# Rescheduling of weight staging, bias staging and step order across the engines of the two-layer routed-adapter pipeline

A Trainium2 kernel in raw Bass, reviewed for correctness before it was run.

## The reference

~~~python
import numpy as np
import jax
import jax.numpy as jnp
def _softmax(x, axis=-1):
    return jax.nn.softmax(x, axis=axis)
def _gelu(x):
    return jax.nn.gelu(x, approximate=True)
def _silu(x):
    return jax.nn.silu(x)
def _sigmoid(x):
    return jax.nn.sigmoid(x)
def _layernorm(x, axis=-1, eps=1e-05):
    m = jnp.mean(x, axis=axis, keepdims=True)
    v = jnp.var(x, axis=axis, keepdims=True)
    return (x - m) / jnp.sqrt(v + eps)
def _scatter_add(tgt, idx, src, axis=0):
    return tgt.at[idx].add(src)
def _segment_sum(src, seg, n):
    return jax.ops.segment_sum(src, seg, n)
kernel_name = 'mk_cond_seq_d2_seqx_r2_ed7e4c'
def setup_inputs(seed: int=0):
    np.random.seed(seed)
    _w = jnp.asarray
    def _rec_inputs():
        import jax
        import jax.numpy as jnp
        _rk = jax.random.key(seed)
        x = -1.528e-05 + 0.9999 * jax.random.normal(jax.random.fold_in(_rk, 1), (128, 128, 1024), jnp.float32)
        _lenS = 128 - jax.random.randint(jax.random.fold_in(_rk, 7), (128,), 0, max(1, 128 // 4) + 1, jnp.int32)
        _lenS2 = 128 - jax.random.randint(jax.random.fold_in(_rk, 8), (128,), 0, max(1, 128 // 4) + 1, jnp.int32)
        itok_B_1_2 = jax.random.randint(jax.random.fold_in(_rk, 11), (128,), 1, 3, jnp.int32)
        return (x, itok_B_1_2)
    x, itok_B_1_2 = _rec_inputs()
    def _L0_cond_setup():
        import jax, jax.numpy as jnp
        import numpy as np
        H = 1024
        K = 512
        R = 3
        B = 8
        S = 1024
        LN_EPS = 1e-05
        key = jax.random.key(seed)
        ks = jax.random.split(key, 8)
        sd_d = 1.0 / np.sqrt(H)
        sd_u = 1.0 / np.sqrt(K)
        return {'role': jax.random.randint(ks[0], (B,), 0, R), 'hidden_states': jax.random.normal(ks[1], (B, S, H), dtype=jnp.float32), 'W_down': jax.random.uniform(ks[2], (R, H, K), jnp.float32, -sd_d, sd_d), 'b_down': jax.random.uniform(ks[3], (R, K), jnp.float32, -sd_d, sd_d), 'W_up': jax.random.uniform(ks[4], (R, K, H), jnp.float32, -sd_u, sd_u), 'b_up': jax.random.uniform(ks[5], (R, H), jnp.float32, -sd_u, sd_u), 'gamma': jnp.ones((R, H), jnp.float32), 'beta': jnp.zeros((R, H), jnp.float32)}
    _L0_cond_all = _L0_cond_setup()
    _L0_cond_in = {k: v for k, v in _L0_cond_all.items() if k in ('W_down', 'b_down', 'W_up', 'b_up', 'gamma', 'beta')}
    del _L0_cond_all
    def _L1_cond_setup():
        import jax, jax.numpy as jnp
        import numpy as np
        B, S, H = (8, 1024, 1024)
        BN = 512
        E = 3
        LN_EPS = 1e-05
        key = jax.random.key(seed)
        ks = jax.random.split(key, 8)
        stream = jax.random.randint(ks[0], (B,), 0, E, dtype=jnp.int32)
        hidden_states = jax.random.normal(ks[1], (B, S, H), dtype=jnp.float32)
        W_down = jax.random.normal(ks[2], (E, H, BN), dtype=jnp.float32) * 0.02
        b_down = jnp.zeros((E, BN), dtype=jnp.float32)
        W_up = jax.random.normal(ks[3], (E, BN, H), dtype=jnp.float32) * 0.02
        b_up = jnp.zeros((E, H), dtype=jnp.float32)
        ln_w = jnp.ones((E, H), dtype=jnp.float32)
        ln_b = jnp.zeros((E, H), dtype=jnp.float32)
        return {'stream': stream, 'hidden_states': hidden_states, 'W_down': W_down, 'b_down': b_down, 'W_up': W_up, 'b_up': b_up, 'ln_w': ln_w, 'ln_b': ln_b}
    _L1_cond_all = _L1_cond_setup()
    _L1_cond_in = {k: v for k, v in _L1_cond_all.items() if k in ('W_down', 'b_down', 'W_up', 'b_up', 'ln_w', 'ln_b')}
    del _L1_cond_all
    return {'x': x, 'itok_B_1_2': itok_B_1_2, 'L0_cond_W_down': _L0_cond_in['W_down'], 'L0_cond_b_down': _L0_cond_in['b_down'], 'L0_cond_W_up': _L0_cond_in['W_up'], 'L0_cond_b_up': _L0_cond_in['b_up'], 'L0_cond_gamma': _L0_cond_in['gamma'], 'L0_cond_beta': _L0_cond_in['beta'], 'L1_cond_W_down': _L1_cond_in['W_down'], 'L1_cond_b_down': _L1_cond_in['b_down'], 'L1_cond_W_up': _L1_cond_in['W_up'], 'L1_cond_b_up': _L1_cond_in['b_up'], 'L1_cond_ln_w': _L1_cond_in['ln_w'], 'L1_cond_ln_b': _L1_cond_in['ln_b']}
def reference(x, itok_B_1_2, L0_cond_W_down, L0_cond_b_down, L0_cond_W_up, L0_cond_b_up, L0_cond_gamma, L0_cond_beta, L1_cond_W_down, L1_cond_b_down, L1_cond_W_up, L1_cond_b_up, L1_cond_ln_w, L1_cond_ln_b):
    import jax
    import jax.numpy as jnp
    def _L0_cond_ref(role, hidden_states, W_down, b_down, W_up, b_up, gamma, beta):
        import jax, jax.numpy as jnp
        import numpy as np
        H = 1024
        K = 512
        R = 3
        B = 8
        S = 1024
        LN_EPS = 1e-05
        h = jnp.einsum('bsh,bhk->bsk', hidden_states, W_down[role]) + b_down[role][:, None, :]
        h = jax.nn.gelu(h, approximate=False)
        u = jnp.einsum('bsk,bkh->bsh', h, W_up[role]) + b_up[role][:, None, :]
        y = hidden_states + u
        mean = jnp.mean(y, axis=-1, keepdims=True)
        var = jnp.mean(jnp.square(y - mean), axis=-1, keepdims=True)
        yn = (y - mean) * jax.lax.rsqrt(var + LN_EPS)
        return yn * gamma[role][:, None, :] + beta[role][:, None, :]
    def _L1_cond_ref(stream, hidden_states, W_down, b_down, W_up, b_up, ln_w, ln_b):
        import jax, jax.numpy as jnp
        import numpy as np
        B, S, H = (8, 1024, 1024)
        BN = 512
        E = 3
        LN_EPS = 1e-05
        Wd = W_down[stream]
        bd = b_down[stream]
        Wu = W_up[stream]
        bu = b_up[stream]
        g = ln_w[stream]
        b = ln_b[stream]
        residual = hidden_states
        h = jnp.einsum('bsh,bhk->bsk', hidden_states, Wd) + bd[:, None, :]
        h = jax.nn.gelu(h, approximate=False)
        h = jnp.einsum('bsk,bkh->bsh', h, Wu) + bu[:, None, :]
        h = residual + h
        mean = jnp.mean(h, axis=-1, keepdims=True)
        var = jnp.mean(jnp.square(h - mean), axis=-1, keepdims=True)
        h = (h - mean) * jax.lax.rsqrt(var + LN_EPS)
        return h * g[:, None, :] + b[:, None, :]
    x = _L0_cond_ref(itok_B_1_2, x, L0_cond_W_down, L0_cond_b_down, L0_cond_W_up, L0_cond_b_up, L0_cond_gamma, L0_cond_beta)
    x = _L1_cond_ref(itok_B_1_2, x, L1_cond_W_down, L1_cond_b_down, L1_cond_W_up, L1_cond_b_up, L1_cond_ln_w, L1_cond_ln_b)
    return x
_drawn_inputs = setup_inputs
def setup_inputs(seed=0):
    import zlib
    import numpy as np
    out = dict(_drawn_inputs(seed))
    spreads = {'L0_cond_gamma': (1.0, 0.2),
     'L0_cond_beta': (0.0, 0.1),
     'L1_cond_b_down': (0.0, 0.308),
     'L1_cond_b_up': (0.0, 0.1),
     'L1_cond_ln_w': (1.0, 0.2),
     'L1_cond_ln_b': (0.0, 0.1)}
    factors = {'L0_cond_b_down': 8.0}
    for name, (base, spread) in spreads.items():
        noise = np.random.default_rng([zlib.crc32(name.encode()), seed]).standard_normal(out[name].shape)
        drawn = base * np.exp(spread * noise) if base else spread * noise
        out[name] = jnp.asarray(drawn.astype(out[name].dtype))
    for name, factor in factors.items():
        out[name] = (out[name] * factor).astype(out[name].dtype)
    return out
~~~

## The kernel before

This version passed the check below.

~~~python
import concourse.bass as bass
import numpy as np
from concourse import mybir
from contextlib import ExitStack
NB = 128
H = 1024
K = 512
NP = NB // 2 + 1
NSLOT = 2 * NP
NPH = 2 * NP
XB = 6
M = 6
EPS = 1e-5
class Pair:
    def __init__(self, c, j=None):
        self.c, self.j = c, j
    def __add__(self, d):
        return Pair(self.c + d, self.j)
    def exists(self):
        return self.j is not None or 0 <= self.c < NPH
    def first(self):
        return self.j is None and self.c == 0
    def layer(self):
        return int(self.c >= NP)
    def times(self, per, plus=0):
        n = per * self.c + plus
        return n if self.j is None else self.j * (per * M) + n
    def slot(self, e):
        return 2 * (self.c % (XB // 2)) + e
    def lap(self, n):
        k = self.c // n + 1
        return k if self.j is None else self.j * (M // n) + k
def routed_adapters(nc, x, xB, itok, Wd, bd, Wu, bu, ga, be, out):
    fp32 = mybir.dt.float32
    fp32r = mybir.dt.float32r
    i32 = mybir.dt.int32
    ALU = mybir.AluOpType
    ACT = mybir.ActivationFunctionType
    ctx = ExitStack()
    with ctx:
        def sb(name, shape, dt=fp32):
            return ctx.enter_context(nc.sbuf_tensor(name, shape, dt))
        def pb(name, shape):
            return ctx.enter_context(nc.psum_tensor(name, shape, fp32))
        def sem(name):
            return ctx.enter_context(nc.semaphore(name))
        wdh = sb("wdh", [128, 8, K], fp32r)
        wdl = sb("wdl", [128, 8, K], fp32r)
        wuh = sb("wuh", [128, 7, 2, K], fp32r)
        wul = sb("wul", [128, 7, 2, K], fp32r)
        rwd = sb("rwd", [128, 2, 2, K])
        rwu = sb("rwu", [128, 2, 2, 2, K])
        cbd = sb("cbd", [128, K])
        cbu = sb("cbu", [128, H])
        cgb = sb("cgb", [128, 2, H])
        xt = sb("xt", [128, XB, H])
        xq = sb("xq", [128, 2, 4, 256])
        xh = sb("xh", [128, 2, H], fp32r)
        xl = sb("xl", [128, 2, H], fp32r)
        hg = sb("hg", [128, 2, K])
        hq = sb("hq", [128, 2, 4, 128])
        hT = sb("hT", [128, 2, K])
        cs = sb("cs", [128, 4, 256])
        hh = sb("hh", [128, 7, 256], fp32r)
        hl = sb("hl", [128, 7, 256], fp32r)
        ys = sb("ys", [128, 2, 4])
        nmean = sb("nmean", [128, 4])
        ssq = sb("ssq", [128, 2, 2, 2])
        var = sb("var", [128, 4])
        rstd = sb("rstd", [128, 4])
        mhalf = sb("mhalf", [128, 1])
        rooth = sb("rooth", [128, 1])
        jf = sb("jf", [128, 1])
        ct = sb("ct", [128, 8])
        ci = sb("ci", [128, 2], i32)
        c_ord = sb("c_ord", [1, NSLOT], i32)
        c_q = sb("c_q", [1, NPH], i32)
        c_new = sb("c_new", [1, NPH], i32)
        rf, tf, kf = (xt[:, 0, (NB + 1) * n:(NB + 1) * (n + 1)] for n in range(3))
        less, z0, z1 = (xt[:, 1, NB * n:NB * (n + 1)] for n in range(3))
        m0, m1, oneh = (xt[:, 2, NSLOT * n:NSLOT * (n + 1)] for n in range(3))
        pD = [pb("pD0", [128, K]), pb("pD1", [128, K])]
        bX = [pb("bX0", [128, K]), pb("bX1", [128, K])]
        bZ = pb("bZ", [128, K])
        xT = pb("xT", [128, H])
        pC = pb("pC", [128, K])
        junk = pC
        zero = xt[:, 3, :]
        it = xt[:, 4, 0:NB + 1].bitcast(i32)
        io = xt[:, 5, 0:NSLOT + 1].bitcast(i32)
        htok = nc.dram_tensor("htok", [2, 128, K], fp32).ap()
        mid = nc.dram_tensor("mid", [NSLOT, 128, H], fp32).ap()
        s_it, s_io, s_id, s_p, s_oh, s_pc, s_ctl = (sem(n) for n in (
            "s_it", "s_io", "s_id", "s_p", "s_oh", "s_pc", "s_ctl"))
        s_rd = [sem(f"s_rd{k}") for k in range(2)]
        s_ru = sem("s_ru")
        f_rd = sem("f_rd")
        f_ru = sem("f_ru")
        s_bd = sem("s_bd")
        s_bu = sem("s_bu")
        s_gb = sem("s_gb")
        s_cb = sem("s_cb")
        s_cg = sem("s_cg")
        s_seen = sem("s_seen")
        s_alone = sem("s_alone")
        s_zero = sem("s_zero")
        s_bits = sem("s_bits")
        s_wdh = sem("s_wdh")
        s_wdl = sem("s_wdl")
        s_wd = [sem(f"s_wd{k}") for k in range(2)]
        s_wuh = sem("s_wuh")
        s_wul = sem("s_wul")
        s_wu = [sem(f"s_wu{k}") for k in range(3)]
        s_sub = sem("s_sub")
        s_xq = [sem(f"s_xq{k}") for k in range(2)]
        s_x = [sem(f"s_x{k}") for k in range(XB)]
        s_st = [sem(f"s_st{k}") for k in range(XB)]
        s_T = sem("s_T")
        s_xh = sem("s_xh")
        s_xl = sem("s_xl")
        s_sd = sem("s_sd")
        s_Da = sem("s_Da")
        s_Db = sem("s_Db")
        s_hg = sem("s_hg")
        s_hs = [sem(f"s_hs{k}") for k in range(2)]
        s_hq = [sem(f"s_hq{k}") for k in range(2)]
        s_H = sem("s_H")
        s_S = sem("s_S")
        s_hh = sem("s_hh")
        s_hl = sem("s_hl")
        s_sx = sem("s_sx")
        s_sz = sem("s_sz")
        s_P = sem("s_P")
        s_v = sem("s_v")
        s_nm = sem("s_nm")
        s_sq = sem("s_sq")
        s_var = sem("s_var")
        s_rs = sem("s_rs")
        s_n = sem("s_n")
        s_z = sem("s_z")
        s_o = sem("s_o")
        def count(eng, s, p, per, plus):
            if p.exists():
                eng.wait_ge(s, p.times(per, plus))
        def steps(eng, body, low, high):
            for c in range(low, M):
                body(Pair(c))
            turns = (NP - 2 - M) // M
            with eng.Fori(0, turns) as j:
                for m in range(M):
                    body(Pair(M + m, j))
            mid_low, mid_high = M + M * turns, NP + 5
            for c in range(mid_low, mid_high):
                body(Pair(c))
            turns = (NPH - 2 - mid_high) // M
            with eng.Fori(0, turns) as j:
                for m in range(M):
                    body(Pair(mid_high + m, j))
            for c in range(mid_high + M * turns, high):
                body(Pair(c))
        def plain_steps(eng, body, low, high):
            for c in range(low, M):
                body(Pair(c))
            turns = (NPH - M) // M
            with eng.Fori(0, turns) as j:
                for m in range(M):
                    body(Pair(M + m, j))
            for c in range(M + M * turns, high):
                body(Pair(c))
        def blocks_landed(eng, p, e):
            if p.layer() == 0:
                eng.wait_ge(s_xq[e], p.times(16, 16))
            else:
                eng.wait_ge(s_xq[e], p.times(64, 64 - 48 * NP))
        def turned(eng, p, e):
            eng.wait_ge(s_T, p.times(2, e + 1 - 2 * NP))
        def new_phase(eng, p):
            return eng.value_load(c_new[0:1, bass.ds(p.times(1), 1)], min_val=0, max_val=1)
        def when_new(eng, p, do):
            if p.first():
                do(p)
            elif p.exists():
                with eng.If(new_phase(eng, p) == 1):
                    do(p)
        class Phases:
            def __init__(self, eng, name):
                self.eng = eng
                self.reg = eng.alloc_register(name)
                eng.reg_mov(self.reg, 0)
            def next(self):
                before = self.eng.snap(self.reg)
                self.eng.reg_add(self.reg, self.reg, 1)
                return before
        b11, b12, b21, b22 = (rwu[:, g, :, n, :] for g in range(2) for n in range(2))
        block = ctx.enter_context(nc.Block())
        @block.sync
        def _(eng):
            eng.dma_start(it[:, 0:NB], itok.rearrange("(a n) -> a n", a=1).broadcast_to([128, NB])).then_inc(s_it, 16)
            eng.dma_start(it[:, NB:NB + 1], itok.rearrange("(n a) -> n a", a=1)).then_inc(s_it, 16)
            eng.wait_ge(s_ctl, 1)
            pd1 = Phases(eng, "sp_pd1")
            pd2 = Phases(eng, "sp_pd2")
            pu = Phases(eng, "sp_pu")
            def adapter(p):
                return bass.ds(eng.value_load(c_q[0:1, bass.ds(p.times(1), 1)], min_val=0, max_val=5), 1)
            def item(p, e):
                s = p.times(2, e - 2 * NP * p.layer())
                return eng.value_load(c_ord[0:1, bass.ds(s, 1)], min_val=0, max_val=NB - 1)
            def quarter(row, c, q):
                eng.wait_ge(f_rd, c * 4 + (q + 1))
                for a in range(4):
                    r = 256 * a + 64 * q
                    eng.dma_start(rwd[32 * a:32 * a + 32, q % 2, :, :],
                                  Wd[row, r:r + 64, :].rearrange("a (k i) n -> (a i) k n", i=32))\
                       .then_inc(s_rd[q % 2], 16)
            def first_weights(p):
                row, c = adapter(p), pd1.next()
                quarter(row, c, 0)
                quarter(row, c, 1)
                count(eng, s_sd, p + -1, 2, 2)
                eng.dma_start(cbd[:, :], bd[row, :].broadcast_to([128, K])).then_inc(s_bd, 16)
            def down_rest(p):
                row, c = adapter(p), pd2.next()
                quarter(row, c, 2)
                quarter(row, c, 3)
            def up_weights(p):
                row, c = adapter(p), pu.next()
                eng.wait_ge(f_ru, c + 1)
                for g in range(2):
                    for a in range(4):
                        r = 128 * a + 64 * g
                        eng.dma_start(rwu[32 * a:32 * a + 32, g, :, :, :].rearrange("p c n k -> p c (n k)"),
                                      Wu[row, r:r + 64, :].rearrange("a (k i) n -> (a i) k n", i=32)).then_inc(s_ru, 16)
            def load_blocks(p, e):
                if not p.exists():
                    return
                if p.layer() == 0:
                    o = item(p, e)
                    count(eng, s_xl, p + -1, 2, e + 1)
                    eng.dma_start(xq[:, e, :, :].rearrange("p b n -> p (b n)"),
                                  xB[bass.ds(o, 1), :, :].rearrange("a p n -> (a p) n")).then_inc(s_xq[e], 16)
                else:
                    o = p.times(2, e - 2 * NP)
                    if (p + -1).layer() == 0:
                        count(eng, s_xl, p + -1, 2, e + 1)
                    else:
                        turned(eng, p + -1, e)
                    for a in range(4):
                        eng.dma_start(xq[32 * a:32 * a + 32, e, :, :],
                                      mid[bass.ds(o, 1), :, 256 * a:256 * a + 256]
                                      .rearrange("a (b j) n -> (a j) b n", j=32)).then_inc(s_xq[e], 16)
            def load_rows(p, e):
                if p.exists():
                    k = p.slot(e)
                    o = item(p, e) if p.layer() == 0 else p.times(2, e - 2 * NP)
                    if (p + -3).exists():
                        eng.wait_ge(s_st[k], (p + -3).lap(3) * 16)
                    eng.dma_start(xt[:, k, :], (x if p.layer() == 0 else mid)[bass.ds(o, 1), :, :]
                                  .rearrange("a p n -> (a p) n")).then_inc(s_x[k], 16)
            def store(p, e):
                if p.exists():
                    k = p.slot(e)
                    o = p.times(2, e) if p.layer() == 0 else item(p, e)
                    if p.layer() == 1 and e == 1:
                        eng.wait_ge(s_st[p.slot(0)], p.lap(3) * 16)
                        eng.sem_inc(s_alone, 1)
                    if p.layer() == 1 and e == 0 and p.j is None and p.c == NPH - 1:
                        eng.wait_ge(s_st[(p + -1).slot(1)], (p + -1).lap(3) * 16)
                    count(eng, s_o, p, 2, e + 1)
                    eng.dma_start((mid if p.layer() == 0 else out)[bass.ds(o, 1), :, :].rearrange("a p n -> (a p) n"),
                                  xt[:, k, :]).then_inc(s_st[k], 16)
            def store_h(p, e):
                if p.exists():
                    if (p + -1).exists():
                        eng.wait_ge(s_hq[e], (p + -1).times(64, 64))
                        eng.sem_inc(s_alone, 1)
                    count(eng, s_hg, p, 2, e + 1)
                    eng.dma_start(htok[e, :, :], hg[:, e, :]).then_inc(s_hs[e], 16)
            def load_h(p, e):
                if p.exists():
                    count(eng, s_H, p + -1, 2, e + 1)
                    eng.sem_inc(s_alone, 1)
                    eng.wait_ge(s_hs[e], p.times(16, 16))
                    for a in range(4):
                        eng.dma_start(hq[32 * a:32 * a + 32, e, :, :],
                                      htok[e, :, 128 * a:128 * a + 128].rearrange("(b j) n -> j b n", j=32))\
                           .then_inc(s_hq[e], 16)
            load_blocks(Pair(0), 0)
            first_weights(Pair(0))
            def step(i):
                v, w, z = i + -1, i + -2, i + -4
                load_h(v, 0)
                store_h(v, 1)
                load_blocks(i + 1, 1)
                load_h(v, 1)
                if not (i + 1).first():
                    when_new(eng, i + 1, first_weights)
                load_rows(w, 0)
                load_rows(w, 1)
                when_new(eng, v, up_weights)
                store(z, 0)
                store_h(i, 0)
                load_blocks(i + 2, 0)
                store(z, 1)
                when_new(eng, i + 1, down_rest)
            steps(eng, step, -1, NPH + 4)
            for k in range(XB):
                p = Pair(NPH - 3 + k // 2)
                eng.wait_ge(s_st[p.slot(k % 2)], p.lap(3) * 16)
        @block.gpsimd
        def _(eng):
            eng.iota(io[:, 0:NSLOT], pattern=[[1, NSLOT]], base=0, channel_multiplier=0).then_inc(s_io, 1)
            eng.iota(io[:, NSLOT:NSLOT + 1], pattern=[[1, 1]], base=0, channel_multiplier=1).then_inc(s_io, 1)
            eng.memset(mhalf[:, :], -0.5).then_inc(s_id, 1)
            eng.memset(rooth[:, :], float(H) ** 0.5).then_inc(s_id, 1)
            eng.memset(zero[:, :], 0.0).then_inc(s_zero, 1)
            eng.wait_ge(s_id, 2)
            eng.wait_ge(s_ctl, 1)
            pg = Phases(eng, "pl_gb")
            pt = Phases(eng, "pl_t1")
            pf = Phases(eng, "pl_tf")
            def adapter(p):
                return bass.ds(eng.value_load(c_q[0:1, bass.ds(p.times(1), 1)], min_val=0, max_val=5), 1)
            def take_bu(p):
                count(eng, s_sx, p + -1, 1, 1)
                eng.dma_start(cbu[:, :], bu[adapter(p), :].broadcast_to([128, H])).then_inc(s_bu, 16)
                c = pt.next()
                eng.wait_ge(s_ru, c * 128 + 128)
                eng.tensor_tensor(b12, b12, b11, ALU.subtract).then_inc(s_sub, 1)
                eng.wait_ge(s_bu, c * 16 + 16)
                eng.tensor_tensor(cbu[:, K:H], cbu[:, K:H], cbu[:, 0:K], ALU.subtract)
            def factors(p):
                c = pf.next()
                eng.wait_ge(s_wul, c * 7 + 2)
                eng.tensor_tensor(b12, b22, b12, ALU.subtract).then_inc(s_sub, 1)
                eng.wait_ge(s_sub, c * 4 + 2)
                eng.tensor_tensor(b11, b12, b11, ALU.subtract).then_inc(s_sub, 1)
            def take_gb(p):
                row = adapter(p)
                count(eng, s_o, p + -1, 2, 2)
                eng.dma_start(cgb[:, 0, :], ga[row, :].broadcast_to([128, H])).then_inc(s_gb, 16)
                eng.dma_start(cgb[:, 1, :], be[row, :].broadcast_to([128, H])).then_inc(s_gb, 16)
                eng.wait_ge(s_gb, pg.next() * 32 + 32)
                eng.tensor_tensor(cgb[:, 0, :], cgb[:, 0, :], rooth[:, 0:1].broadcast_to([128, H]), ALU.mult)
            def norm(p):
                if p.exists():
                    n = 2 * (p.c % 2)
                    count(eng, s_var, p, 1, 1)
                    eng.tensor_tensor(rstd[:, n:n + 2], var[:, n:n + 2], mhalf[:, 0:1].broadcast_to([128, 2]), ALU.pow)\
                       .then_inc(s_rs, 1)
            def shift(p, e):
                if p.exists():
                    k = p.slot(e)
                    count(eng, s_z, p, 2, e + 1)
                    eng.tensor_tensor(xt[:, k, :], xt[:, k, :], cgb[:, 1, :], ALU.add).then_inc(s_o, 1)
            def sums(p):
                if p.exists():
                    a1, a2 = hT[:, 0, 0:256], hT[:, 0, 256:512]
                    b1, b2 = hT[:, 1, 0:256], hT[:, 1, 256:512]
                    count(eng, s_hl, p + -1, 4, 3)
                    count(eng, s_H, p, 2, 2)
                    eng.tensor_tensor(cs[:, 0, :], b1, b2, ALU.add).then_inc(s_S, 1)
                    count(eng, s_S, p, 4, 1)
                    eng.tensor_tensor(cs[:, 1, :], cs[:, 0, :], a1, ALU.subtract).then_inc(s_S, 1)
                    eng.tensor_tensor(cs[:, 2, :], a1, b1, ALU.subtract).then_inc(s_S, 1)
                    count(eng, s_S, p, 4, 2)
                    eng.tensor_tensor(cs[:, 3, :], a2, cs[:, 1, :], ALU.subtract).then_inc(s_S, 1)
            take_gb(Pair(0))
            def step(i):
                u, w, v = i + -3, i + -2, i + -1
                sums(w)
                norm(u + -1)
                shift(u + -1, 0)
                when_new(eng, w, factors)
                shift(u + -1, 1)
                if u.exists():
                    if not u.first():
                        when_new(eng, u, take_gb)
                    eng.drain().then_inc(s_cg, 1)
                if v.exists():
                    when_new(eng, v, take_bu)
                    eng.drain().then_inc(s_cb, 1)
            plain_steps(eng, step, 0, NPH + 4)
        @block.tensor
        def _(eng):
            eng.wait_ge(s_oh, 2)
            eng.matmul(pC[0:1, 0:NSLOT], jf[:, :], oneh[:, :], start=True, stop=True)
            eng.matmul(pC[0:1, NSLOT:2 * NSLOT], rf[:, NB:NB + 1], oneh[:, :], start=False, stop=True,
                       skip_group_check=True).then_inc(s_pc, 1)
            eng.wait_ge(s_zero, 1)
            for bank in pD + bX:
                eng.matmul(bank[:, :], zero[:, 0:128], zero[:, 0:K], start=True, stop=True)
            eng.matmul(bZ[:, :], zero[:, 0:128], zero[:, 0:K], start=True, stop=True).then_inc(s_bits, 1)
            def down(i, e, q):
                if i.exists():
                    if q == 0:
                        count(eng, s_xl, i, 2, e + 1)
                        count(eng, s_sd, i, 2, e + 1)
                    if e == 0 and q % 2 == 0:
                        count(eng, s_wd[q // 2], i, 1, 1)
                    for k in (2 * q, 2 * q + 1):
                        for n, (a, w) in enumerate(((xh, wdh), (xh, wdl), (xl, wdh))):
                            last = eng.matmul(pD[e][:, :], a[:, e, 128 * k:128 * k + 128], w[:, k, :],
                                              start=False, stop=(k == 7 and n == 2), skip_group_check=True)
                    if e == 1:
                        last.then_inc(s_Db, 1)
                    elif q == 3:
                        last.then_inc(s_Da, 1)
            def product(u, n, left, bank, start=False):
                if u.exists():
                    count(eng, s_wu[min(n // 2, 2)], u, 1, 1)
                    for c in range(2):
                        for m, (a, w) in enumerate(((hh, wuh), (hh, wul), (hl, wuh))):
                            last = eng.matmul(bank[:, :], a[:, left, 128 * c:128 * c + 128], w[:, n, c, :],
                                              start=(start and c == 0 and m == 0), stop=(c == 1 and m == 2),
                                              skip_group_check=True)
                    last.then_inc(s_P, 1)
            def step(i):
                u = i + -3
                X = bX[u.c % 2]
                count(eng, s_hl, u, 4, 1)
                count(eng, s_sx, u, 1, 1)
                product(u, 0, 0, X)
                down(i, 0, 0)
                count(eng, s_hl, u, 4, 2)
                count(eng, s_sz, u, 1, 1)
                product(u, 1, 1, bZ)
                down(i, 0, 1)
                count(eng, s_v, u, 7, 1)
                product(u, 2, 2, X)
                down(i, 0, 2)
                count(eng, s_hl, u, 4, 3)
                count(eng, s_v, u, 7, 2)
                product(u, 3, 4, bZ)
                down(i, 0, 3)
                count(eng, s_v, u, 7, 3)
                product(u, 4, 3, X)
                down(i, 1, 0)
                count(eng, s_hl, u, 4, 4)
                count(eng, s_v, u, 7, 4)
                product(u, 5, 5, bZ, True)
                down(i, 1, 1)
                count(eng, s_v, u, 7, 5)
                product(u, 6, 6, X)
                down(i, 1, 2)
                down(i, 1, 3)
            plain_steps(eng, step, 0, NPH + 3)
        @block.scalar
        def _(eng):
            eng.wait_ge(s_ctl, 1)
            pd = [Phases(eng, f"ac_pd{g}") for g in range(2)]
            pg = [Phases(eng, f"ac_pu{g}") for g in range(3)]
            def high_wd(p, c, q):
                count(eng, s_Db, p + -1, 4, q + 1)
                eng.wait_ge(s_rd[q % 2], c * 128 + 64 * (q // 2 + 1))
                eng.activation(wdh[:, 2 * q:2 * q + 2, :], rwd[:, q % 2, :, :], ACT.Copy).then_inc(s_wdh, 1)
            def take_wd_0(p):
                c = pd[0].next()
                eng.wait_ge(s_bd, c * 16 + 16)
                high_wd(p, c, 0)
                high_wd(p, c, 1)
            def take_wd_1(p):
                c = pd[1].next()
                high_wd(p, c, 2)
                high_wd(p, c, 3)
            def high_wu(n, block):
                eng.activation(wuh[:, n, :, :], block, ACT.Copy).then_inc(s_wuh, 1)
            def take_wu_0(p):
                c = pg[0].next()
                count(eng, s_P, p + -1, 7, 2)
                eng.wait_ge(s_ru, c * 128 + 128)
                high_wu(0, b11)
                eng.wait_ge(s_sub, c * 4 + 1)
                high_wu(1, b12)
            def take_wu_1(p):
                c = pg[1].next()
                count(eng, s_P, p + -1, 7, 4)
                eng.wait_ge(s_sub, c * 4 + 2)
                high_wu(2, b12)
                high_wu(3, b22)
            def take_wu_2(p):
                c = pg[2].next()
                eng.wait_ge(s_sub, c * 4 + 3)
                count(eng, s_P, p + -1, 7, 7)
                high_wu(4, b11)
                high_wu(5, b21)
                eng.wait_ge(s_sub, c * 4 + 4)
                high_wu(6, b12)
            def high_x(p, e):
                if p.exists():
                    if p.layer() == 0:
                        blocks_landed(eng, p, e)
                        src = xq[:, e, :, :].rearrange("p b n -> p (b n)")
                    else:
                        turned(eng, p, e)
                        src = xT[:, :]
                    if e == 0:
                        count(eng, s_Da, p + -1, 1, 1)
                    else:
                        count(eng, s_Db, p + -1, 4, 4)
                    eng.activation(xh[:, e, :], src, ACT.Copy).then_inc(s_xh, 1)
            def gelu(p, e):
                if p.exists():
                    if e == 0:
                        count(eng, s_Da, p, 1, 1)
                    else:
                        count(eng, s_Db, p, 4, 4)
                    if (p + -1).exists():
                        eng.wait_ge(s_hs[e], (p + -1).times(16, 16))
                    eng.activation(hg[:, e, :], pD[e][:, :], ACT.Gelu).then_inc(s_hg, 1)
            def seed_d(p, e):
                if p.exists():
                    count(eng, s_hg, p + -1, 2, e + 1)
                    eng.activation(pD[e][:, :], cbd[:, :], ACT.Copy).then_inc(s_sd, 1)
            def seed_x(p):
                if p.exists():
                    count(eng, s_cb, p, 1, 1)
                    count(eng, s_v, p + -2, 7, 7)
                    eng.activation(bX[p.c % 2][:, :], cbu[:, 0:K], ACT.Copy).then_inc(s_sx, 1)
            def seed_z(p):
                if p.exists():
                    count(eng, s_v, p + -1, 7, 6)
                    eng.activation(bZ[:, :], cbu[:, K:H], ACT.Copy).then_inc(s_sz, 1)
            def high_h(w, g):
                u = w + -1
                if w.exists():
                    count(eng, s_P, u, 7, 2 * g + 1)
                    if g == 0:
                        count(eng, s_H, w, 2, 1)
                        dst, src = hh[:, 0, :], hT[:, 0, 0:256]
                    elif g == 3:
                        count(eng, s_H, w, 2, 2)
                        dst, src = hh[:, 5:7, :], hT[:, :, 256:512]
                    else:
                        count(eng, s_S, w, 4, 2 * g)
                        dst, src = hh[:, 2 * g - 1:2 * g + 1, :], cs[:, 2 * g - 2:2 * g, :]
                    eng.activation(dst, src, ACT.Copy).then_inc(s_hh, 1)
            def square(u, e, m):
                if u.exists():
                    b = u.c % 2
                    n = 2 * b + e
                    k = 2 * e + m
                    if m == 0:
                        count(eng, s_nm, u, 2, e + 1)
                    count(eng, s_sq, u, 4, k)
                    eng.activation(junk[:, :], xt[:, u.slot(e), K * m:K * m + K], ACT.Square, bias=nmean[:, n:n + 1],
                                   accum_out=ssq[:, b, m, e:e + 1]).then_inc(s_sq, 1)
            def normal(p, e):
                if p.exists():
                    n, k = 2 * (p.c % 2) + e, p.slot(e)
                    count(eng, s_rs, p, 1, 1)
                    count(eng, s_n, p, 2, e + 1)
                    eng.activation(xt[:, k, :], xt[:, k, :], ACT.Copy, scale=rstd[:, n:n + 1]).then_inc(s_z, 1)
            eng.wait_ge(s_bits, 1)
            def step(i):
                u, w = i + -3, i + -2
                when_new(eng, u, take_wu_2)
                high_x(i, 1)
                when_new(eng, i, take_wd_1)
                gelu(i + -1, 1)
                seed_d(i, 1)
                high_h(w, 0)
                high_h(w, 1)
                when_new(eng, w, take_wu_0)
                normal(u + -1, 0)
                high_x(i + 1, 0)
                gelu(i, 0)
                high_h(w, 2)
                normal(u + -1, 1)
                seed_z(w)
                seed_x(w)
                when_new(eng, i + 1, take_wd_0)
                seed_d(i + 1, 0)
                when_new(eng, w, take_wu_1)
                square(u, 0, 0)
                square(u, 0, 1)
                high_h(w, 3)
                square(u, 1, 0)
                square(u, 1, 1)
            steps(eng, step, -1, NPH + 4)
        @block.vector
        def _(eng):
            chain = [0]
            def link(ins):
                chain[0] += 1
                ins.then_inc(s_p, 1)
                eng.wait_ge(s_p, chain[0])
            n0, n1, par0, par1, own, pos, edge = (ct[:, n:n + 1] for n in range(7))
            eng.wait_ge(s_it, 32)
            eng.wait_ge(s_io, 2)
            eng.tensor_copy(jf[:, :], io[:, NSLOT:NSLOT + 1]).then_inc(s_oh, 1)
            link(eng.tensor_scalar(tf[:, :], it[:, :], 0.0, 3.0, ALU.is_lt, ALU.mult))
            link(eng.tensor_tensor(tf[:, :], tf[:, :], it[:, :], ALU.add))
            link(eng.tensor_scalar(rf[:, :], tf[:, :], 0.0, 2.0, ALU.max, ALU.min))
            eng.tensor_scalar(z0[:, :], rf[:, 0:NB], 0.0, None, ALU.is_equal).then_inc(s_p, 1)
            eng.tensor_scalar(z1[:, :], rf[:, 0:NB], 1.0, None, ALU.is_equal).then_inc(s_p, 1)
            eng.scalar_tensor_tensor(out=kf[:, 0:NB], in0=rf[:, 0:NB], scalar=float(NB), in1=io[:, 0:NB],
                                     op0=ALU.mult, op1=ALU.add).then_inc(s_p, 1)
            chain[0] += 3
            link(eng.scalar_tensor_tensor(out=own, in0=rf[:, NB:NB + 1], scalar=float(NB),
                                          in1=io[:, NSLOT:NSLOT + 1], op0=ALU.mult, op1=ALU.add))
            eng.reduce_sum(n0, z0[:, :], mybir.AxisListType.X).then_inc(s_p, 1)
            eng.reduce_sum(n1, z1[:, :], mybir.AxisListType.X).then_inc(s_p, 1)
            chain[0] += 2
            link(eng.tensor_scalar(less[:, :], kf[:, 0:NB], own, None, ALU.is_lt))
            eng.tensor_copy(ci[:, :], ct[:, 0:2]).then_inc(s_p, 1)
            chain[0] += 1
            link(eng.reduce_sum(pos, less[:, :], mybir.AxisListType.X))
            link(eng.tensor_scalar(ci[:, :], ci[:, :], 1, None, ALU.bitwise_and))
            link(eng.tensor_copy(ct[:, 2:4], ci[:, :]))
            eng.tensor_scalar(m0[:, :], io[:, 0:NSLOT], n0, par0, ALU.is_ge, ALU.mult).then_inc(s_p, 1)
            chain[0] += 1
            link(eng.tensor_scalar(edge, n1, n0, par0, ALU.add, ALU.add))
            eng.tensor_tensor(m0[:, :], io[:, 0:NSLOT], m0[:, :], ALU.subtract).then_inc(s_p, 1)
            chain[0] += 1
            link(eng.tensor_scalar(m1[:, :], io[:, 0:NSLOT], edge, par1, ALU.is_ge, ALU.mult))
            link(eng.tensor_tensor(m0[:, :], m0[:, :], m1[:, :], ALU.subtract))
            eng.tensor_scalar(oneh[:, :], m0[:, :], float(NB - 1), pos, ALU.min, ALU.is_equal).then_inc(s_oh, 1)
            eng.wait_ge(s_pc, 1)
            heads = pC[0:1, NSLOT:2 * NSLOT].rearrange("p (n two) -> p n two", two=2)[:, :, 0]
            eng.tensor_copy(c_ord[:, :], pC[0:1, 0:NSLOT])
            eng.tensor_copy(c_q[:, 0:NP], heads)
            eng.memset(c_new[:, 0:1], 1)
            link(eng.tensor_scalar(c_q[:, NP:NPH], heads, 3.0, None, ALU.add))
            eng.tensor_tensor(c_new[:, 1:NPH], c_q[:, 1:NPH], c_q[:, 0:NPH - 1], ALU.not_equal).then_inc(s_ctl, 1)
            eng.sem_inc(f_rd, 2)
            eng.sem_inc(f_ru, 1)
            eng.wait_ge(s_ctl, 1)
            pd = [Phases(eng, f"ve_pd{g}") for g in range(2)]
            pg = [Phases(eng, f"ve_pu{g}") for g in range(3)]
            def low_wd(c, q):
                eng.wait_ge(s_wdh, c * 4 + (q + 1))
                s = slice(2 * q, 2 * q + 2)
                eng.tensor_tensor(wdl[:, s, :], rwd[:, q % 2, :, :], wdh[:, s, :].bitcast(fp32), ALU.subtract)\
                   .then_inc(s_wdl, 1)
                eng.wait_ge(s_wdl, c * 4 + (q + 1))
                eng.sem_inc(f_rd, 1)
            def take_wd_0(p):
                c = pd[0].next()
                low_wd(c, 0)
                low_wd(c, 1)
            def take_wd_1(p):
                c = pd[1].next()
                low_wd(c, 2)
                low_wd(c, 3)
            def low_wu(c, n, block):
                eng.wait_ge(s_wuh, c + (n + 1))
                eng.tensor_tensor(wul[:, n, :, :], block, wuh[:, n, :, :].bitcast(fp32), ALU.subtract)\
                   .then_inc(s_wul, 1)
            def take_wu_0(p):
                c = pg[0].next()
                low_wu(c * 7, 0, b11)
                low_wu(c * 7, 1, b12)
                eng.wait_ge(s_wul, c * 7 + 2)
                eng.sem_inc(s_seen, 1)
            def take_wu_1(p):
                c = pg[1].next()
                low_wu(c * 7, 2, b12)
                low_wu(c * 7, 3, b22)
                eng.wait_ge(s_sub, c * 4 + 3)
                eng.tensor_tensor(b12, b21, b12, ALU.subtract).then_inc(s_sub, 1)
                eng.wait_ge(s_wul, c * 7 + 4)
                eng.sem_inc(s_seen, 1)
            def take_wu_2(p):
                c = pg[2].next()
                low_wu(c * 7, 4, b11)
                low_wu(c * 7, 5, b21)
                low_wu(c * 7, 6, b12)
                eng.wait_ge(s_wul, c * 7 + 7)
                eng.sem_inc(f_ru, 1)
            def ready(p, s):
                if p.exists():
                    eng.sem_inc(s, 1)
            def transpose_x(p, e):
                if p.exists() and p.layer() == 1:
                    blocks_landed(eng, p, e)
                    if e == 0:
                        count(eng, s_xl, p + -1, 2, 2)
                    else:
                        count(eng, s_xl, p, 2, 1)
                    eng.transpose(xT[:, :].rearrange("p (k b j) -> p k b j", b=4, j=32),
                                  xq[:, e, :, :].rearrange("p b (k i) -> p k b i", i=32)).then_inc(s_T, 1)
            def low_x(p, e):
                if p.exists():
                    src = xT[:, :] if p.layer() == 1 else xq[:, e, :, :].rearrange("p b n -> p (b n)")
                    count(eng, s_xh, p, 2, e + 1)
                    eng.tensor_tensor(xl[:, e, :], src, xh[:, e, :].bitcast(fp32), ALU.subtract).then_inc(s_xl, 1)
            def transpose_h(p, e):
                if p.exists():
                    eng.wait_ge(s_hq[e], p.times(64, 64))
                    count(eng, s_S, p + -1, 4, 4)
                    count(eng, s_hl, p + -1, 4, 4)
                    eng.transpose(hT[:, e, :].rearrange("p (k b j) -> p k b j", b=4, j=32),
                                  hq[:, e, :, :].rearrange("p b (k i) -> p k b i", i=32)).then_inc(s_H, 1)
            def low_h(w, g):
                if w.exists():
                    if g == 0:
                        blocks, src = hl[:, 0, :], hT[:, 0, 0:256]
                        high = hh[:, 0, :]
                    elif g == 3:
                        blocks, src, high = hl[:, 5:7, :], hT[:, :, 256:512], hh[:, 5:7, :]
                    else:
                        n = 2 * g - 1
                        blocks, high = hl[:, n:n + 2, :], hh[:, n:n + 2, :]
                        src = cs[:, n - 1:n + 1, :]
                    count(eng, s_hh, w, 4, g + 1)
                    eng.tensor_tensor(blocks, src, high.bitcast(fp32), ALU.subtract).then_inc(s_hl, 1)
            def half(u, e, n):
                return xt[:, u.slot(e), K * n:K * n + K]
            def onto(u, n, bank, e, m):
                if u.exists():
                    if n < 3:
                        eng.wait_ge(s_x[u.slot(e)], u.lap(3) * 16)
                    count(eng, s_P, u, 7, n)
                    eng.tensor_tensor(half(u, e, m), bank[:, :], half(u, e, m), ALU.add).then_inc(s_v, 1)
            def last_onto(u, n, bank, e, m, after):
                if u.exists():
                    b = u.c % 2
                    if after is not None:
                        count(eng, s_v, u, 7, after)
                    count(eng, s_P, u, 7, n)
                    eng.scalar_tensor_tensor(out=half(u, e, m), in0=bank[:, :], scalar=1.0, in1=half(u, e, m),
                                             op0=ALU.mult, op1=ALU.add,
                                             accum_out=ys[:, b, 2 * e + m:2 * e + m + 1]).then_inc(s_v, 1)
            def mean(u, e, n):
                if u.exists():
                    b = u.c % 2
                    count(eng, s_v, u, 7, n)
                    eng.tensor_scalar(nmean[:, 2 * b + e:2 * b + e + 1], ys[:, b, 2 * e:2 * e + 1],
                                      ys[:, b, 2 * e + 1:2 * e + 2], -1.0 / H, ALU.add, ALU.mult).then_inc(s_nm, 1)
            def variance(u):
                if u.exists():
                    b = u.c % 2
                    count(eng, s_sq, u, 4, 4)
                    eng.scalar_tensor_tensor(out=var[:, 2 * b:2 * b + 2], in0=ssq[:, b, 0, :], scalar=H * EPS,
                                             in1=ssq[:, b, 1, :], op0=ALU.add, op1=ALU.add).then_inc(s_var, 1)
            def scale(u, e):
                if u.exists():
                    n, k = 2 * (u.c % 2) + e, u.slot(e)
                    count(eng, s_sq, u, 4, 2 * e + 2)
                    count(eng, s_cg, u, 1, 1)
                    eng.scalar_tensor_tensor(out=xt[:, k, :], in0=xt[:, k, :], scalar=nmean[:, n:n + 1],
                                             in1=cgb[:, 0, :], op0=ALU.add, op1=ALU.mult).then_inc(s_n, 1)
            def step(i):
                u, w = i + -3, i + -2
                X = bX[u.c % 2]
                transpose_h(w, 0)
                transpose_h(w, 1)
                onto(u, 1, X, 0, 0)
                low_x(i, 1)
                when_new(eng, u, take_wu_2)
                ready(u, s_wu[2])
                when_new(eng, i, take_wd_1)
                ready(i, s_wd[1])
                onto(u, 2, bZ, 1, 1)
                low_h(w, 0)
                variance(u + -1)
                scale(u + -1, 0)
                onto(u, 3, X, 0, 1)
                transpose_x(i + 1, 0)
                low_h(w, 1)
                when_new(eng, w, take_wu_0)
                ready(w, s_wu[0])
                last_onto(u, 4, bZ, 0, 1, 3)
                scale(u + -1, 1)
                last_onto(u, 5, X, 1, 1, 2)
                low_x(i + 1, 0)
                last_onto(u, 6, bZ, 0, 0, 1)
                mean(u, 0, 6)
                when_new(eng, i + 1, take_wd_0)
                ready(i + 1, s_wd[0])
                transpose_x(i + 1, 1)
                low_h(w, 2)
                when_new(eng, w, take_wu_1)
                ready(w, s_wu[1])
                last_onto(u, 7, X, 1, 0, None)
                mean(u, 1, 7)
                low_h(w, 3)
            steps(eng, step, -1, NPH + 4)
_OUT = ((NB, 128, H), "float32")
def kernel(x, itok_B_1_2, L0_cond_W_down, L0_cond_b_down, L0_cond_W_up, L0_cond_b_up, L0_cond_gamma, L0_cond_beta,
           L1_cond_W_down, L1_cond_b_down, L1_cond_W_up, L1_cond_b_up, L1_cond_ln_w, L1_cond_ln_b):
    import concourse.bacc as bacc
    from concourse.bass_utils import run_bass_kernel_spmd
    given = {
        "x": x,
        "xB": np.asarray(x).reshape(NB, 128, 4, 8, 32).transpose(0, 2, 4, 3, 1).reshape(NB, 128, H),
        "itok": itok_B_1_2,
        "Wd": np.concatenate([L0_cond_W_down, L1_cond_W_down]),
        "bd": np.concatenate([L0_cond_b_down, L1_cond_b_down]),
        "Wu": np.concatenate([L0_cond_W_up, L1_cond_W_up]),
        "bu": np.concatenate([L0_cond_b_up, L1_cond_b_up]),
        "ga": np.concatenate([L0_cond_gamma, L1_cond_ln_w]),
        "be": np.concatenate([L0_cond_beta, L1_cond_ln_b]),
    }
    nc = bacc.Bacc("TRN2", target_bir_lowering=False, num_devices=1)
    arrays, args = {}, []
    for name, a in given.items():
        a = np.ascontiguousarray(a)
        arrays[f"in_{name}"] = a
        args.append(nc.dram_tensor(f"in_{name}", a.shape, mybir.dt.from_np(a.dtype), kind="ExternalInput").ap())
    out = nc.dram_tensor("out_0", _OUT[0], mybir.dt.from_np(np.dtype(_OUT[1])), kind="ExternalOutput").ap()
    routed_adapters(nc, *args, out)
    r = run_bass_kernel_spmd(nc, [arrays], core_ids=[0])
    return r.results[0]["out_0"]
~~~

## The change

The change aims to shorten stalls when an adapter switch falls inside the software pipeline. The first two down-weight quarters arrive as one set of DMAs with a semaphore of their own, and the first up-weights are requested two steps earlier. The last up-weight factor moves from VectorE to GpSimd, and GpSimd stages the up bias and gamma/beta nearer to their use. ScalarE and VectorE bodies are split into `begin` and `end` halves, so each loop body runs the end of one step followed by the start of the next and weight conversion sits behind work on the critical path.

~~~diff
--- before.py
+++ after.py
@@ -91,9 +91,9 @@
         htok = nc.dram_tensor("htok", [2, 128, K], fp32).ap()
         mid = nc.dram_tensor("mid", [NSLOT, 128, H], fp32).ap()
         s_it, s_io, s_id, s_p, s_oh, s_pc, s_ctl = (sem(n) for n in (
             "s_it", "s_io", "s_id", "s_p", "s_oh", "s_pc", "s_ctl"))
-        s_rd = [sem(f"s_rd{k}") for k in range(2)]
+        s_rd = [sem(f"s_rd{k}") for k in range(3)]
         s_ru = sem("s_ru")
         f_rd = sem("f_rd")
         f_ru = sem("f_ru")
         s_bd = sem("s_bd")
@@ -157,8 +157,13 @@
                 for m in range(M):
                     body(Pair(mid_high + m, j))
             for c in range(mid_high + M * turns, high):
                 body(Pair(c))
+        def halves(begin, end):
+            def body(i):
+                end(i + -1)
+                begin(i)
+            return body
         def plain_steps(eng, body, low, high):
             for c in range(low, M):
                 body(Pair(c))
             turns = (NPH - M) // M
@@ -205,19 +210,24 @@
                 return bass.ds(eng.value_load(c_q[0:1, bass.ds(p.times(1), 1)], min_val=0, max_val=5), 1)
             def item(p, e):
                 s = p.times(2, e - 2 * NP * p.layer())
                 return eng.value_load(c_ord[0:1, bass.ds(s, 1)], min_val=0, max_val=NB - 1)
+            def first_half(row, c):
+                eng.wait_ge(f_rd, c * 4 + 2)
+                for a in range(4):
+                    eng.dma_start(rwd[32 * a:32 * a + 32, :, :, :].rearrange("p q c n -> p (q c) n"),
+                                  Wd[row, 256 * a:256 * a + 128, :].rearrange("a (k i) n -> (a i) k n", i=32))\
+                       .then_inc(s_rd[0], 16)
             def quarter(row, c, q):
                 eng.wait_ge(f_rd, c * 4 + (q + 1))
                 for a in range(4):
                     r = 256 * a + 64 * q
                     eng.dma_start(rwd[32 * a:32 * a + 32, q % 2, :, :],
                                   Wd[row, r:r + 64, :].rearrange("a (k i) n -> (a i) k n", i=32))\
-                       .then_inc(s_rd[q % 2], 16)
+                       .then_inc(s_rd[q - 1], 16)
             def first_weights(p):
                 row, c = adapter(p), pd1.next()
-                quarter(row, c, 0)
-                quarter(row, c, 1)
+                first_half(row, c)
                 count(eng, s_sd, p + -1, 2, 2)
                 eng.dma_start(cbd[:, :], bd[row, :].broadcast_to([128, K])).then_inc(s_bd, 16)
             def down_rest(p):
                 row, c = adapter(p), pd2.next()
@@ -296,14 +306,17 @@
                 if not (i + 1).first():
                     when_new(eng, i + 1, first_weights)
                 load_rows(w, 0)
                 load_rows(w, 1)
-                when_new(eng, v, up_weights)
+                if not v.first():
+                    when_new(eng, v, up_weights)
                 store(z, 0)
                 store_h(i, 0)
                 load_blocks(i + 2, 0)
                 store(z, 1)
                 when_new(eng, i + 1, down_rest)
+                if (i + 1).first():
+                    up_weights(i + 1)
             steps(eng, step, -1, NPH + 4)
             for k in range(XB):
                 p = Pair(NPH - 3 + k // 2)
                 eng.wait_ge(s_st[p.slot(k % 2)], p.lap(3) * 16)
@@ -334,8 +347,10 @@
                 eng.wait_ge(s_wul, c * 7 + 2)
                 eng.tensor_tensor(b12, b22, b12, ALU.subtract).then_inc(s_sub, 1)
                 eng.wait_ge(s_sub, c * 4 + 2)
                 eng.tensor_tensor(b11, b12, b11, ALU.subtract).then_inc(s_sub, 1)
+                eng.wait_ge(s_wul, c * 7 + 3)
+                eng.tensor_tensor(b12, b21, b12, ALU.subtract).then_inc(s_sub, 1)
             def take_gb(p):
                 row = adapter(p)
                 count(eng, s_o, p + -1, 2, 2)
                 eng.dma_start(cgb[:, 0, :], ga[row, :].broadcast_to([128, H])).then_inc(s_gb, 16)
@@ -364,23 +379,21 @@
                     eng.tensor_tensor(cs[:, 1, :], cs[:, 0, :], a1, ALU.subtract).then_inc(s_S, 1)
                     eng.tensor_tensor(cs[:, 2, :], a1, b1, ALU.subtract).then_inc(s_S, 1)
                     count(eng, s_S, p, 4, 2)
                     eng.tensor_tensor(cs[:, 3, :], a2, cs[:, 1, :], ALU.subtract).then_inc(s_S, 1)
-            take_gb(Pair(0))
             def step(i):
-                u, w, v = i + -3, i + -2, i + -1
+                u, w = i + -3, i + -2
                 sums(w)
                 norm(u + -1)
+                if w.exists():
+                    when_new(eng, w, take_bu)
+                    eng.drain().then_inc(s_cb, 1)
                 shift(u + -1, 0)
                 when_new(eng, w, factors)
                 shift(u + -1, 1)
                 if u.exists():
-                    if not u.first():
-                        when_new(eng, u, take_gb)
+                    when_new(eng, u, take_gb)
                     eng.drain().then_inc(s_cg, 1)
-                if v.exists():
-                    when_new(eng, v, take_bu)
-                    eng.drain().then_inc(s_cb, 1)
             plain_steps(eng, step, 0, NPH + 4)
         @block.tensor
         def _(eng):
             eng.wait_ge(s_oh, 2)
@@ -451,15 +464,16 @@
             pd = [Phases(eng, f"ac_pd{g}") for g in range(2)]
             pg = [Phases(eng, f"ac_pu{g}") for g in range(3)]
             def high_wd(p, c, q):
                 count(eng, s_Db, p + -1, 4, q + 1)
-                eng.wait_ge(s_rd[q % 2], c * 128 + 64 * (q // 2 + 1))
+                eng.wait_ge(s_rd[max(q - 1, 0)], c * 64 + 64)
                 eng.activation(wdh[:, 2 * q:2 * q + 2, :], rwd[:, q % 2, :, :], ACT.Copy).then_inc(s_wdh, 1)
             def take_wd_0(p):
                 c = pd[0].next()
-                eng.wait_ge(s_bd, c * 16 + 16)
                 high_wd(p, c, 0)
                 high_wd(p, c, 1)
+                eng.wait_ge(s_bd, c * 16 + 16)
+                eng.sem_inc(s_seen, 1)
             def take_wd_1(p):
                 c = pd[1].next()
                 high_wd(p, c, 2)
                 high_wd(p, c, 3)
@@ -551,16 +565,17 @@
                     count(eng, s_rs, p, 1, 1)
                     count(eng, s_n, p, 2, e + 1)
                     eng.activation(xt[:, k, :], xt[:, k, :], ACT.Copy, scale=rstd[:, n:n + 1]).then_inc(s_z, 1)
             eng.wait_ge(s_bits, 1)
-            def step(i):
-                u, w = i + -3, i + -2
-                when_new(eng, u, take_wu_2)
+            def begin(i):
                 high_x(i, 1)
-                when_new(eng, i, take_wd_1)
                 gelu(i + -1, 1)
                 seed_d(i, 1)
-                high_h(w, 0)
+                high_h(i + -2, 0)
+                when_new(eng, i + -3, take_wu_2)
+                when_new(eng, i, take_wd_1)
+            def end(i):
+                u, w = i + -3, i + -2
                 high_h(w, 1)
                 when_new(eng, w, take_wu_0)
                 normal(u + -1, 0)
                 high_x(i + 1, 0)
@@ -576,9 +591,9 @@
                 square(u, 0, 1)
                 high_h(w, 3)
                 square(u, 1, 0)
                 square(u, 1, 1)
-            steps(eng, step, -1, NPH + 4)
+            steps(eng, halves(begin, end), -1, NPH + 5)
         @block.vector
         def _(eng):
             chain = [0]
             def link(ins):
@@ -656,10 +671,8 @@
             def take_wu_1(p):
                 c = pg[1].next()
                 low_wu(c * 7, 2, b12)
                 low_wu(c * 7, 3, b22)
-                eng.wait_ge(s_sub, c * 4 + 3)
-                eng.tensor_tensor(b12, b21, b12, ALU.subtract).then_inc(s_sub, 1)
                 eng.wait_ge(s_wul, c * 7 + 4)
                 eng.sem_inc(s_seen, 1)
             def take_wu_2(p):
                 c = pg[2].next()
@@ -740,24 +753,26 @@
                     count(eng, s_sq, u, 4, 2 * e + 2)
                     count(eng, s_cg, u, 1, 1)
                     eng.scalar_tensor_tensor(out=xt[:, k, :], in0=xt[:, k, :], scalar=nmean[:, n:n + 1],
                                              in1=cgb[:, 0, :], op0=ALU.add, op1=ALU.mult).then_inc(s_n, 1)
-            def step(i):
+            def begin(i):
                 u, w = i + -3, i + -2
-                X = bX[u.c % 2]
                 transpose_h(w, 0)
                 transpose_h(w, 1)
-                onto(u, 1, X, 0, 0)
+                onto(u, 1, bX[u.c % 2], 0, 0)
                 low_x(i, 1)
+                onto(u, 2, bZ, 1, 1)
                 when_new(eng, u, take_wu_2)
                 ready(u, s_wu[2])
                 when_new(eng, i, take_wd_1)
                 ready(i, s_wd[1])
-                onto(u, 2, bZ, 1, 1)
                 low_h(w, 0)
+            def end(i):
+                u, w = i + -3, i + -2
+                X = bX[u.c % 2]
+                onto(u, 3, X, 0, 1)
                 variance(u + -1)
                 scale(u + -1, 0)
-                onto(u, 3, X, 0, 1)
                 transpose_x(i + 1, 0)
                 low_h(w, 1)
                 when_new(eng, w, take_wu_0)
                 ready(w, s_wu[0])
@@ -775,9 +790,9 @@
                 ready(w, s_wu[1])
                 last_onto(u, 7, X, 1, 0, None)
                 mean(u, 1, 7)
                 low_h(w, 3)
-            steps(eng, step, -1, NPH + 4)
+            steps(eng, halves(begin, end), -1, NPH + 5)
 _OUT = ((NB, 128, H), "float32")
 def kernel(x, itok_B_1_2, L0_cond_W_down, L0_cond_b_down, L0_cond_W_up, L0_cond_b_up, L0_cond_gamma, L0_cond_beta,
            L1_cond_W_down, L1_cond_b_down, L1_cond_W_up, L1_cond_b_up, L1_cond_ln_w, L1_cond_ln_b):
     import concourse.bacc as bacc
~~~

## The check

The check is the build for the chip, then a run in the instruction-level simulator with its race detector on. The run must end, and the outputs must be finite and agree with the reference within bounds. The ways it can end:

A. it passes
B. a data race: two accesses to the same memory (SBUF, PSUM or DRAM) that nothing orders, a PSUM bank conflict among them
C. a semaphore race: a wait that different increments can meet, or an increment or clear that is not ordered with a wait and can change what the wait sees
D. deadlock or hang: instructions wait on each other for ever, whether the build finds the cycle, the simulator stops, or the run times out
E. NaN or inf turns up in an output or on the way
F. wrong values: finite, but they differ from the reference by more than the check allows
G. a read of memory that was never written or still holds another tile's data, or an access out of bounds
H. the build refuses the kernel: no space, an operand or instruction that the hardware rules do not allow, or a check of the builder such as low-precision accumulation
I. the chip stops the program with an error

## The review, before the run

**Down weights (`rwd`, `s_rd`, `f_rd`).** `first_half` waits `c * 4 + 2`, which is the initial 2 plus four releases per earlier phase. Both slots are therefore free. Row 256a + 32k + i lands at (q c) = k, the same place as before. Four DMAs give 64 per phase on `s_rd[0]`, and quarters 2 and 3 give 64 each on `s_rd[1]` and `s_rd[2]`. `high_wd` waits `c * 64 + 64` on index 0, 0, 1, 2. Safe.

**`cbd`.** The `s_bd` wait now follows the conversions but still precedes `seed_d(i + 1, 0)`. `s_seen` is now raised by two engines, but nothing waits on it.

**Up-weight factors.** `s_sub` still rises by 4 per phase, now all from GpSimd. The fourth subtract overwrites `b12` after `s_wul >= c*7+3`, so ScalarE's and VectorE's reads are done. The third subtract reads `b12` on the same engine. The Trainium skill's GPSIMD Engine Reference says each core keeps its own 16 partitions in every instruction, so this order likely holds on a chip. `f_ru` still follows `s_wul` 7c+7, which implies the fourth subtract.

**Halves and loops.** `halves` runs `end(-2)`, `begin(-1)`, … `end(133)`, `begin(134)`. The two extra halves touch only pairs that do not exist. The loops cover 6–59 and 70–123. In the second loop the oldest pair is 70 − 5 = 65, still layer 1. `s_v` is raised in the order 1..7 as before.

**Deadlock.** GpSimd `factors(w)` in step i now needs VectorE's `low_wu(2)` in `end(i)`. The work before that needs `s_cg(i-4)` from GpSimd step i−1 and `first_weights(i+1)`, which precedes the stores in SP step i. `take_bu(w)` needs `up_weights(w)` from SP step i−1, which at worst needs `take_wu_2(i-3)` in `begin(i)`. No cycle found.

**`cbu`, the place that deserves the least trust.** GpSimd writes it in `take_bu`: a DMA, then `cbu[:, K:H]` minus `cbu[:, 0:K]` with no increment of its own, then `eng.drain().then_inc(s_cb, 1)`. ScalarE reads it in `seed_x` and `seed_z`. Only `seed_x` has `count(eng, s_cb, p, 1, 1)`. `seed_z` waits only for `count(eng, s_v, p + -1, 7, 6)`, and it is issued before `seed_x`.

In the earlier version `take_bu(v)` ended GpSimd step i−1 for pair i−2. The next step's `sums(w)` came after that drain. ScalarE's `high_h(w, 1)` waits on `s_S(w)`, so `seed_z(w)` was ordered by GpSimd program order.

Now `take_bu(w)` runs in step i after `sums(w)` and `norm(u + -1)`. Those `s_S` and `s_rs` increments precede the bias write and prove nothing about it.

Take pair 0, i = 2, which is always new:
- GpSimd does `sums(0)`, starts the `cbu` DMA, does the `b12` subtract (`s_sub` = 1), waits `s_bu`, subtracts into `cbu[:, K:H]`, drains and raises `s_cb`.
- ScalarE's `take_wu_0(0)` waits `s_sub >= 1`, raised before the `s_bu` wait. `high_h(0, 2)` waits `s_S >= 4`, raised earlier still.
- `seed_z(0)` has no wait at all, because pair −1 does not exist. It reads `cbu[:, K:H]` with nothing after the DMA landing or the subtract.

For later new pairs, `s_v(u)` 6 comes from VectorE, whose newest dependence on GpSimd past `take_bu` is `s_cg(i-4)` from step i−1. The read is again unordered with the write. The work between probably gives the right timing, so values may come out correct, but a detector based on ordering should report it.

**Numerics and layout.** The arithmetic is unchanged. `cgb` keeps its `s_o` and `s_cg` guards. PSUM banks keep their `s_P`, `s_v`, `s_sx` and `s_sz` guards.

Chances: A 13%, B 75%, C 3%, D 4%, E 1%, F 2%, G 1%, H 1%, I 0%.

Forecast: B

## The result

The version failed with a data race.

~~~text
RaceCondition: Single-core race (core 0)
READ(cbu) without proper synchronization with prior op WRITE(cbu) that updates s_bu to 16, but this READ only waited on s_bu >= 0. The prior op is SDMA packets on SWDGE queue 0 (qPoolDynamic) engines 0,1,2,3,4,5,6,7,8,9,10,11,12,13,14,15 (#0 on engine 0).
Prior Instruction I-10239 :  PL DMACopy out=[dt.float32@cbu_set:[[1024, 128], [1, 1024]], R64[Pool_bcreg0_lo:Pool_bcreg0_hi]] in=[dt.float32@in_bu_set:R[Pool_tmp_10237][[0, 128], [1, 1024]], R64[Pool_bcreg0_lo:Pool_bcreg0_hi]] queue=qPoolDynamic mode=Copy oob_is_err=True cce_op=AluOpType.bypass single_packet=False ant_dge_precooked=False  update:S[s_bu]+=16
Current Instruction I-14600 : ACT Activation out=[dt.float32@bZ_set:[[512, 128], [1, 512]]] in=[dt.float32@cbu_set+512:[[1024, 128], [1, 512]], 0, 1, 0] func=ActivationFunctionType.Copy  update:S[s_sz]++1
~~~

## The repair

A later version passed the same check. Against the failing version:

~~~diff
--- before.py
+++ after.py
@@ -528,11 +528,11 @@
                     eng.activation(pD[e][:, :], cbd[:, :], ACT.Copy).then_inc(s_sd, 1)
             def seed_x(p):
                 if p.exists():
-                    count(eng, s_cb, p, 1, 1)
                     count(eng, s_v, p + -2, 7, 7)
                     eng.activation(bX[p.c % 2][:, :], cbu[:, 0:K], ACT.Copy).then_inc(s_sx, 1)
             def seed_z(p):
                 if p.exists():
+                    count(eng, s_cb, p, 1, 1)
                     count(eng, s_v, p + -1, 7, 6)
                     eng.activation(bZ[:, :], cbu[:, K:H], ACT.Copy).then_inc(s_sz, 1)
             def high_h(w, g):
~~~

## Which parts matter

Each of these was run through the same check:

- only the part of the repair at lines 531 to 531 (from `count(eng, s_cb, p, 1, 1)`) of the failing version: failed with a data race, as before
- only the part of the repair at lines 536 to 536 (from `count(eng, s_v, p + -1, 7, 6)`) of the failing version: passed the check

## Why

The fault is a bias block that ScalarE can read while its load is still in flight. The buffer is `cbu`. GpSimd fills it in `take_bu` with a DMA, and then rewrites the upper half with `eng.tensor_tensor(cbu[:, K:H], cbu[:, K:H], cbu[:, 0:K], ALU.subtract)`. The load counts on `s_bu`, on which only GpSimd waits; the end of load and rewrite together is announced by the following `eng.drain().then_inc(s_cb, 1)`.

ScalarE has two readers in the `end` body, in the order `seed_z(w)` then `seed_x(w)`. In the failing version only `seed_x` held `count(eng, s_cb, p, 1, 1)`, so the first reader ran ahead of the wait.

That order of the two readers was already present in the version that passed. What protected `seed_z` there was GpSimd program order:

- For pair 0, `take_bu(v)` ran at the end of GpSimd step 1, and was followed by its drain.
- `sums(0)` ran at the start of step 2.
- ScalarE's `high_h(w, 1)` waits on `s_S`, which `sums` raises, and it precedes `seed_z(w)`. Passing that wait therefore implied that the bias was ready.

The change moved `when_new(eng, w, take_bu)` and its drain into step 2, after `sums(w)` and `norm(u + -1)`. The instructions that raise `s_S` for pair 0 now come before the DMA in GpSimd's program. The other nearby wait is `eng.wait_ge(s_sub, c * 4 + 1)` in `take_wu_0`. The subtract that meets it comes before `eng.wait_ge(s_bu, c * 16 + 16)`, so it says nothing about the landing. The wait inside `seed_z`, `count(eng, s_v, p + -1, 7, 6)`, emits nothing for pair 0, because pair −1 does not exist.

The tool's message fits this exactly. The write is the GpSimd DMA that takes `s_bu` to 16, which is the first up-bias load. The read is the activation from `cbu_set+512` into `bZ_set` that updates `s_sz`, which is `seed_z`. It "only waited on s_bu >= 0", meaning that no chain of waits reached ScalarE from that DMA.

The trip can be counted out. `seed_x(0)` waits for `s_cb` ≥ 1 on the same engine, and every later `seed_z` follows it. Only `seed_z(0)` can therefore precede knowledge of the first load. It sits in `end(2)`, called from the unrolled `body(Pair(3))`.

The repair adds `count(eng, s_cb, p, 1, 1)` to `seed_z`, and that line alone passed. It is a cure, not a silencing of the check. `s_cb` follows GpSimd's wait on `s_bu`, the subtract and the drain, so the load and the difference are both finished before the read.

Removing the wait from `seed_x` has no part in the cure. That removal alone failed as before. It is only safe beside the addition because `seed_z(p)` precedes `seed_x(p)` on ScalarE. The guard against the next overwrite, `count(eng, s_sx, p + -1, 1, 1)` in `take_bu`, still covers both reads, since `seed_x` is the later one.

The evidence leaves three things open. The move of `take_bu` was not run apart from the rest of the change. Later new pairs appear unordered by the same reasoning, but the report names only the first load. The failing run also does not show whether the value read was wrong.

## On a chip

Harm is possible on a chip: if `seed_z` runs early, `bZ` is seeded with unwritten, partly landed or not yet differenced bias, and the outputs would be silently wrong. This rests on the code and on the Trainium skill's "Trainium Architecture — The Big Picture", which calls unsynchronised concurrent access to one memory a real hazard. Whether the work in between would usually hide it by timing is not run.

## The review in hindsight

The review was right in letter, buffer and reader. The deciding step was to list both ScalarE readers of `cbu`, note that "Only `seed_x` has `count(eng, s_cb, p, 1, 1)`", and ask what had ordered `seed_z` before the change. It found the implicit chain through `s_S` and saw that moving `take_bu` behind `sums` broke it.

It then checked waits that might still have ordered pair 0: `s_sub`, `s_S`, and the `s_v` wait that is not emitted. The tool's read is that pair-0 access. The claim about later new pairs was argued from the code, and the run neither confirms nor refutes it.

## What to carry to other kernels

When a producer is moved later in its own engine's program, list every reader of its buffer and find the wait that orders each one. A reader without a wait of its own may have relied on another semaphore that the producer's engine raised afterwards. Put the ready wait no later than the first reader in program order on each engine, on every path that reaches a reader. Check the first trip separately, since waits on an earlier trip may not be emitted there.
